# A change to a kernel

A Trainium2 kernel in Tile. Each change is traced through the code before it is run; then its result is given, and at the end why.

## The inputs

The reference program's inputs, by name, type and shape:

~~~text
L0_attn_x: float32 [2, 1024, 512]
L0_attn_Wq: float32 [512, 512]
L0_attn_bq: float32 [512]
L0_attn_Bq: float32 [16, 512]
L0_attn_Aq: float32 [512, 16]
L0_attn_Wk: float32 [512, 512]
L0_attn_bk: float32 [512]
L0_attn_Bk: float32 [16, 512]
L0_attn_Ak: float32 [512, 16]
L0_attn_Wv: float32 [512, 512]
L0_attn_bv: float32 [512]
L0_attn_Bv: float32 [16, 512]
L0_attn_Av: float32 [512, 16]
L0_attn_Wo: float32 [512, 512]
L0_attn_bo: float32 [512]
L0_attn_Bo: float32 [16, 512]
L0_attn_Ao: float32 [512, 16]
L0_ffn_Wg: float32 [512, 8]
L0_ffn_W1: float32 [8, 512, 704]
L0_ffn_W3: float32 [8, 512, 704]
L0_ffn_W2: float32 [8, 704, 512]
L0_ffn_sw1: float32 [512, 704]
L0_ffn_sw3: float32 [512, 704]
L0_ffn_sw2: float32 [704, 512]
~~~

## The kernel

This version passes the check below. Parts that the changes do not touch are left out, as marked.

~~~python
# ... lines 1 to 4 stand in the diff
from concourse.masks import make_identity
from concourse._compat import with_exitstack
F32 = mybir.dt.float32
F32R = mybir.dt.float32r
I32 = mybir.dt.int32
AF = mybir.ActivationFunctionType
ALU = mybir.AluOpType
AX = mybir.AxisListType
PSUM = bass.MemoryType.PSUM
DRAM = bass.MemoryType.DRAM
P = 128
B, L, D = 2, 1024, 512
T = B * L
NH, HD = 16, 32
NG = 4
KC = D // P
R = 16
LORA = 0.5
# ... lines 23 to 30 stand in the diff
@with_exitstack
def kernel_body(
    ctx, tc, xT, x, wT, bqk, bvo, lB, lAT, wg, w13, w2, s13, s2, out
):
    nc = tc.nc
    pe, act, dve, pool, sp = nc.tensor, nc.scalar, nc.vector, nc.gpsimd, nc.sync
    def f(ap):
        return ap.bitcast(F32)
    const = ctx.enter_context(tc.tile_pool(name="const", bufs=1, side="left"))
# ... lines 40 to 45 stand in the diff
    pool.memset(ones32, 1.0)
# ... lines 47 to 54 stand in the diff
    Qs = [stk.tile([98, 4, 512], F32R, name=f"qs{i}") for i in range(3)]
    for k_ in Ks:
        pool.memset(f(k_[96:98, :, :]), -1.0)
    qk_d = {}
    for w in range(2):
        for b in range(B):
            for g in range(NG):
                for hl in range(2):
                    qk_d[w, b, g, hl] = dram.tile([P, L], F32, name=f"qkd{w}{b}{g}{hl}")
    v_d = [dram.tile([L, D], F32, name=f"vd{b}") for b in range(B)]
    def load_k(g):
        kt = Ks[g % 2]
        for blk, hl in ((0, 0), (1, 1), (2, 0)):
            sp.dma_start(
                out=f(kt[32 * blk : 32 * blk + 32]),
                in_=qk_d[1, g // NG, g % NG, hl].rearrange("(h p) t -> p h t", p=32),
            )
    def load_q(u):
        g, qb = u // 2, u % 2
        for blk, hl in ((0, 0), (1, 0), (2, 1)):
            sp.dma_start(
                out=f(Qs[u % 3][32 * blk : 32 * blk + 32]),
                in_=qk_d[0, g // NG, g % NG, hl].rearrange("(h p) t -> p h t", p=32)[
# ... lines 78 to 87 stand in the diff
        sp.dma_start(out=lA_sb, in_=lAT)
        wh = [wp.tile([P, KC, D], F32R, name=f"wh{i}") for i in range(3)] + [wo_h]
        wl = [wp.tile([P, KC, D], F32R, name=f"wl{i}") for i in range(3)] + [wo_l]
        bv_bc = wp.tile([P, D], F32, name="bv_bc")
# ... lines 92 to 98 stand in the diff
        def prep_w(i, raws):
            for k in range(KC):
                lp = ps.tile([P, D], F32, name=f"lp{i}{k}", tag="ps")
                pe.matmul(
                    lp, lB_sb[:, i, k * P : k * P + P], lA_sb[:, i, :], start=True, stop=True
                )
                dve.scalar_tensor_tensor(raws[k], lp, LORA, raws[k], ALU.mult, ALU.add)
                act.copy(wh[i][:, k, :], raws[k])
                dve.tensor_tensor(wl[i][:, k, :], raws[k], f(wh[i][:, k, :]), ALU.subtract)
# ... lines 108 to 114 stand in the diff
                act.copy(hi, raw)
                dve.tensor_tensor(lo, raw, f(hi), ALU.subtract)
                res.append((hi, lo))
            return res
        def proj_qk(tb, xs, w, g):
            b, c0 = tb // 2, (tb % 2) * 512
            o = ps.tile([P, 512], F32, name=f"o{tb}{w}{g}", tag="ps")
            n = 0
            for k in range(KC):
                hi, lo = xs[k]
                a = wh[w][:, k, g * P : g * P + P]
                c = wl[w][:, k, g * P : g * P + P]
# ... lines 127 to 132 stand in the diff
            act.activation(oh, o, AF.Identity, bias=bias)
            dve.scalar_tensor_tensor(ol, o, bias, f(oh), ALU.add, ALU.subtract)
            sp.dma_start(out=qk_d[w, b, g, 0][:, c0 : c0 + 512], in_=f(oh))
            sp.dma_start(out=qk_d[w, b, g, 1][:, c0 : c0 + 512], in_=f(ol))
        def proj_v(tb, xs, t4):
            o = ps.tile([P, 512], F32, name=f"v{tb}{t4}", tag="ps")
            n = 0
            for k in range(KC):
                hi, lo = (z[:, t4 * P : t4 * P + P] for z in xs[k])
# ... lines 142 to 151 stand in the diff
        xs = load_x(0)
# ... lines 153 to 160 stand in the diff
                prep_w(2, load_w(2))
            for t4 in range(4):
                proj_v(tb, xs, t4)
            if tb == 0:
                prep_w(3, load_w(3))
            if tb < 3:
                xs = load_x(tb + 1)
            if tb == 1:
                load_k(0)
                load_q(0)
# ... lines 171 to 245 stand in the diff
            for pr in range(2):
                sb = big.tile([P, 2, 512], F32, name=f"st{t}_{pr}", tag="st")
                for j in range(2):
                    h = pr * 2 + j
                    pe.matmul(
                        sb[:, j, :],
                        Ks[g % 2][:, h, kc * P : kc * P + P],
                        Qs[u % 3][:, h, :],
# ... lines 254 to 263 stand in the diff
            if kc == 0:
                avs[u] = avp.tile([P, 512], F32, name=f"av{u}", tag="av")
            for h in range(4):
                pe.matmul(
                    avs[u][32 * h : 32 * h + 32, :],
                    vts[g][:, kc, 32 * h : 32 * h + 32],
                    pts[t, h // 2][:, h % 2, :],
                    start=kc == 0,
                    stop=kc == 7,
# ... lines 273 to 287 stand in the diff
            parts.append(lambda h: accs[u, h // 2][:, h % 2, :])
            for i, pf in enumerate(parts):
                for h in range(4):
                    pe.matmul(
                        sm[32 * h : 32 * h + 32, :],
                        ones32,
                        pf(h),
                        start=i == 0,
                        stop=i == len(parts) - 1,
# ... lines 297 to 303 stand in the diff
            dve.tensor_tensor(at_l[:, g % NG, cs], avt, f(at_h[:, g % NG, cs]), ALU.subtract)
        def load_v(g):
            vts[g] = ap.tile([P, 8, P], F32, name=f"vt{g}", tag="vt", bufs=2)
            sp.dma_start(
                out=vts[g],
                in_=v_d[g // NG].rearrange("(c p) d -> p c d", p=P)[
                    :, :, (g % NG) * P : (g % NG) * P + P
                ],
            )
        def load_res(b):
            for i in range(8):
                r0 = b * L + i * P
                sp.dma_start(out=x1[b][:, i, 0:D], in_=x[r0 : r0 + P, :])
                pool.tensor_tensor(x1[b][:, i, 0:D], x1[b][:, i, 0:D], bo_bc, ALU.add)
        def oproj(b, i):
            o = one.tile([P, 512], F32, name=f"op{b}{i}", tag="one")
            n = 0
            for k in range(KC):
                hi = at_h[:, k, i * P : i * P + P]
                lo = at_l[:, k, i * P : i * P + P]
                for lhs, rhs in ((hi, wo_h), (lo, wo_h), (hi, wo_l)):
                    pe.matmul(o, lhs, rhs[:, k, :], start=n == 0, stop=n == 11)
                    n += 1
            row = x1[b][:, i, 0:D]
            dve.tensor_tensor(row, o, row, ALU.add)
# ... lines 329 to 336 stand in the diff
                if u >= 1 and u + 2 < NU:
                    load_q(u + 2)
                if u % 2 == 0 and 2 <= u and u // 2 + 1 < B * NG:
                    load_k(u // 2 + 1)
                if u % 2 == 0 and u // 2 + 1 < B * NG:
                    load_v(u // 2 + 1)
                if u % 8 == 5:
# ... lines 344 to 404 stand in the diff
        nw = 1 if c == 5 else 2
        for j in range(nw):
            n = 0
            for k in range(KC):
                ws = [wt[:, q, (k * nw + j) * P : (k * nw + j) * P + P] for q in range(2)]
                for lhs, rhs in ((ws[0], xt[0]), (ws[0], xt[1]), (ws[1], xt[0])):
                    pe.matmul(
                        hp[:, j * 256 : j * 256 + 256], lhs, rhs[:, k, :],
                        start=n == 0, stop=n == 11,
                    )
                    n += 1
        hs = fr.tile([P, 2, 256], F32R, name=f"hs{e}_{blk}_{c}", tag="hs", bufs=7)
        sl = fr.tile([P, 256], F32, name=f"sl{e}_{blk}_{c}", tag="sl", bufs=2)
        if c < 5:
            act.activation(sl, hp[:, 0:256], AF.Silu)
            dve.tensor_tensor(sl, hp[:, 256:512], sl, ALU.mult)
            act.copy(hs[:, 0, :], sl)
            dve.tensor_tensor(hs[:, 1, :], sl, f(hs[:, 0, :]), ALU.subtract)
        else:
            act.activation(sl[64:128], hp[0:64, 0:256], AF.Silu)
            dve.tensor_tensor(sl[64:128], hp[64:128, 0:256], sl[64:128], ALU.mult)
            act.copy(hs[0:64, 0, :], sl[64:128])
            act.copy(hs[64:128, 1, :], sl[64:128])
            dve.tensor_tensor(
                hs[64:128, 0, :], sl[64:128], f(hs[64:128, 1, :]), ALU.subtract
            )
        return hs
    def ffn2(e, blk, hss, half):
        o = bank(f"y{e}_{blk}_{half}", "y", 2)
        cs = slice(half * P, half * P + P)
        n = 0
        for c in range(6):
            hs, wt = hss[c], wchunk[e, 6 + c]
            if c < 5:
                mm = (
                    (hs[:, 0, cs], wt[:, 0, :]),
                    (hs[:, 1, cs], wt[:, 0, :]),
                    (hs[:, 0, cs], wt[:, 1, :]),
                )
            else:
                mm = ((hs[:, 0, cs], wt[:, 0, :]), (hs[0:64, 0, cs], wt[0:64, 1, :]))
            for lhs, rhs in mm:
# ... lines 447 to 506 stand in the diff
        def t2(nm):
            return fl.tile([P, NT], F32, name=nm)
        def t1(nm):
            return fl.tile([P, E], F32, name=nm)
        def bc(a):
            return a.rearrange("p (t o) -> p t o", o=1).to_broadcast([P, NT, E])
        tt = dve.tensor_tensor
        mx, sm, gate = t2("mx"), t2("rsum"), t2("gate")
        dve.tensor_reduce(mx, lg, AX.X, ALU.max)
        ex = t3("ex")
        tt(ex, lg, bc(mx), ALU.subtract)
        act.activation(ex, ex, AF.Exp)
        dve.tensor_reduce(sm, ex, AX.X, ALU.add)
        dve.reciprocal(gate, sm)
        oh, fv = t3("oh"), t2("fv")
        tt(oh, lg, bc(mx), ALU.is_equal)
        tt(oh, oh, efirst, ALU.mult)
# ... lines 524 to 529 stand in the diff
            pe.matmul(pt_[:, : n * w], onesq, src, start=True, stop=True)
            a = fl.tile([P, n, w], F32, name=f"sca{nm}")
            c = fl.tile([P, n, w], F32, name=f"scb{nm}")
            dve.tensor_copy(a, pt_[:, : n * w].rearrange("p (t e) -> p t e", e=w))
            sh = 1
            while sh < n:
                dve.tensor_copy(c[:, :sh, :], a[:, :sh, :])
                tt(c[:, sh:, :], a[:, sh:, :], a[:, : n - sh, :], ALU.add)
                a, c = c, a
                sh *= 2
            piv = pi[:, : n * w].rearrange("p (t e) -> p t e", e=w)
            dve.tensor_copy(dst[:, 0:1, :], piv[:, 0:1, :])
# ... lines 542 to 548 stand in the diff
        dve.tensor_scalar(keep, ps1, float(CAP), None, ALU.is_le)
        tt(oh, oh, erow, ALU.mult)
        dve.tensor_reduce(flat, oh, AX.X, ALU.add)
        tt(flat, flat, ps1, ALU.add)
        for b in range(B):
            tt(
                x1[b][:, :, D : D + 1],
                gate[:, b * 8 : b * 8 + 8].rearrange("p (t o) -> p t o", o=1),
                keep[:, b * 8 : b * 8 + 8].rearrange("p (t o) -> p t o", o=1),
                ALU.mult,
# ... lines 559 to 565 stand in the diff
        dve.tensor_scalar(filled, tot[:, NT - 1, :], float(CAP), None, ALU.min)
        ca, cb = t1("ca"), t1("cb")
        dve.memset(ca[:, 0:1], 0.0)
        dve.tensor_scalar(ca[:, 1:], filled[:, : E - 1], -1.0, float(CAP), ALU.mult, ALU.add)
        sh = 1
        while sh < E:
            dve.tensor_copy(cb[:, :sh], ca[:, :sh])
            tt(cb[:, sh:], ca[:, sh:], ca[:, : E - sh], ALU.add)
# ... lines 574 to 576 left out
        tt(
            ge, bc(rank),
            ca.rearrange("p (o e) -> p o e", o=1).to_broadcast([P, NT, E]), ALU.is_gt,
        )
        tt(
            ge, ge,
            filled.rearrange("p (o e) -> p o e", o=1).to_broadcast([P, NT, E]), ALU.mult,
        )
        ds_ = t2("dslot")
        dve.tensor_reduce(ds_, ge, AX.X, ALU.add)
        tt(ds_, ds_, rank, ALU.add)
        tt(flat, flat, ds_, ALU.subtract)
        tt(flat, flat, keep, ALU.mult)
        tt(flat, flat, ds_, ALU.add)
        dve.tensor_scalar(slot_i, flat, -1.0, None, ALU.add)
        for i in range(NT):
            pool.indirect_dma_start(
                out=xd_d,
                out_offset=bass.IndirectOffsetOnAxis(ap=slot_i[:, i : i + 1], axis=0),
# ... lines 596 to 614 stand in the diff
                out_offset=bass.IndirectOffsetOnAxis(ap=slot_i[:, i : i + 1], axis=0),
# ... lines 616 to 682 stand in the diff
    import concourse.bacc as bacc
    from concourse.bass_utils import run_bass_kernel_spmd
    g = lambda n: np.asarray(inputs[n])
    a = lambda n: g("L0_attn_" + n)
    m = lambda n: g("L0_ffn_" + n)
    def pack13(w1, w3):
        w1 = w1.reshape(KC, P, H).transpose(1, 0, 2)
        w3 = w3.reshape(KC, P, H).transpose(1, 0, 2)
        cs = []
        for c in range(6):
            s = slice(c * P, min(c * P + P, H))
            cs.append(np.concatenate([w1[:, :, s], w3[:, :, s]], axis=2).reshape(P, -1))
        return np.concatenate(cs, axis=1)
    def pack2(w):
        cs = [w[c * P : c * P + P] for c in range(5)]
        cs.append(np.concatenate([w[640:], w[640:]], axis=0))
        return np.concatenate(cs, axis=1)
    x = a("x").reshape(T, D)
    arrays = {
        "xT": x.reshape(4, 512, KC, P).transpose(0, 2, 3, 1),
        "x": x,
        "wT": np.stack([a("W" + n).T.reshape(KC, P, D) for n in "qkvo"]),
# ... lines 705 to 729 left out
~~~

## The check

Each version is built for the chip and then run in the instruction-level simulator with its race detector on. The run must end, and the outputs must be finite and agree with the reference within bounds. A version can fail by a data race, a semaphore race, a deadlock, NaN or inf, wrong values, a read of memory that it has not written, or a refusal by the build. The simulator fills memory that was never written with NaN and refuses most reads of bytes that still belong to an earlier tile. Tile gives a tile its slot at its first write; tiles of one tag take their slots in the order in which the code first writes them, while other ready work may be reordered; a deadlock over slots is found when the kernel is built. The race detector takes semaphore waits and drains, with what follows from them, as order. Queue order serves between TensorE's matmuls and transposes, except in the row-tile case below; on another engine it does not order a compute instruction's write after an earlier compute instruction's read, whatever the distance. It also counts as data races, when nothing orders them, two engines on one PSUM bank and 32-partition quadrant, reads included; two matmuls from different row tiles of one tiling mode into one bank and quadrant; and two Pool instructions in which different Q7 cores both read or both write the same 16 partitions, the cores being counted from each operand's start partition. A wait on an engine's compute instruction covers its earlier compute instructions. Most reads of SBUF or PSUM bytes last written under another tensor's name are refused, padding included.

## Change 1, to the kernel above

~~~diff
--- before.py
+++ after.py
@@ -1,4 +1,5 @@
 from contextlib import ExitStack
+from itertools import cycle
 import concourse.bass as bass
 import concourse.tile as tile
 from concourse import mybir
@@ -23,8 +24,21 @@
 SCALE = HD ** -0.5
 E, CAP, H = 8, 256, 704
 EPS = 1e-5
+RSEED = 0x5F3759DF - 0x400000 + 0x40000000
 NT = T // P
 LEAD = 11
+PTB = 11
+MAN1 = {mybir.EngineType.PE}
+MAN3 = {mybir.EngineType.PE}
+DIRECT = (3, 7)
+FIN = 1
+NRM = 7
+XTB = 5
+RB = 2
+BTB = 4
+AHEAD = 5
+W2_AT = {2: (0, 1), 3: (2,), 4: (3,), 5: (4, 5)}
+MPJ, MPP = 0, 3
 W13 = 5 * 1024 + 512
 W2W = 6 * 512
 XW = D + 2
@@ -40,6 +54,8 @@
     dram = ctx.enter_context(tc.tile_pool(name="dram", bufs=1, space=DRAM))
     x1p0 = ctx.enter_context(tc.tile_pool(name="x1p0", bufs=1, side="left"))
     x1a = x1p0.tile([P, 8, XW], F32, name="x1a")
+    x1p1 = ctx.enter_context(tc.tile_pool(name="x1p1", bufs=1, side="right"))
+    x1b = x1p1.tile([P, 8, XW], F32, name="x1b")
     ident = const.tile([P, P], F32, name="ident")
     make_identity(nc, ident)
     ones32 = const.tile([P, 32], F32, name="ones32")
@@ -47,8 +63,12 @@
     bqk_sb = const.tile([P, 8], F32, name="bqk_sb")
     bo_bc = const.tile([P, D], F32, name="bo_bc")
     att_left = ExitStack()
-    wop = att_left.enter_context(tc.tile_pool(name="wop", bufs=1, side="left"))
     stk = att_left.enter_context(tc.tile_pool(name="stk", bufs=1, side="left"))
+    mp_ = att_left.enter_context(tc.tile_pool(name="mp_", bufs=2, side="left"))
+    att_right = ExitStack()
+    wop = att_right.enter_context(tc.tile_pool(name="wop", bufs=1, side="right"))
+    one_ps = ExitStack()
+    one = one_ps.enter_context(tc.tile_pool(name="one", bufs=3, space=PSUM))
     wo_h = wop.tile([P, KC, D], F32R, name="wo_h")
     wo_l = wop.tile([P, KC, D], F32R, name="wo_l")
     Ks = [stk.tile([98, 4, 1024], F32R, name=f"ks{i}") for i in range(2)]
@@ -78,10 +98,55 @@
                     :, :, qb * 512 : qb * 512 + 512
                 ],
             )
-    with ExitStack() as ph1:
+    NU = B * NG * 2
+    mts, pts, avs, accs, vts = {}, {}, {}, {}, {}
+    def s1_step(s, part=None):
+        u, j = s // 8, s % 8
+        g = u // 2
+        if j == 0 and part in (None, 0):
+            mts[u] = mp_.tile([P, 32], F32, name=f"mt{u}", tag="mt", bufs=2)
+        h = j // 2
+        for qt in (2 * (j % 2), 2 * (j % 2) + 1):
+            for kh in range(2):
+                if part not in (None, 2 * (qt % 2) + kh):
+                    continue
+                s1 = one.tile([P, 512], F32, name=f"s1_{u}_{h}_{qt}_{kh}", tag="one")
+                pe.matmul(
+                    s1,
+                    Qs[u % 3][0:96, h, qt * P : qt * P + P],
+                    Ks[g % 2][0:96, h, kh * 512 : kh * 512 + 512],
+                    start=True,
+                    stop=True,
+                )
+                c = (h * 4 + qt) * 2 + kh
+                dve.tensor_reduce(mts[u][:, c : c + 1], s1, AX.X, ALU.max)
+        if j == MPJ and part in (None, MPP) and u:
+            finish_max(u - 1)
+    def finish_max(u):
+        m2 = mp_.tile([P, 16], F32, name=f"m2_{u}", tag="m2", bufs=2)
+        dve.tensor_reduce(
+            m2, mts[u].rearrange("p (a b) -> p a b", b=2), AX.X, ALU.max
+        )
+        mp = one.tile([P, 512], F32, name=f"mp{u}", tag="one")
+        pe.transpose(mp[0:16, 0:P], m2, ident)
+        mh = mp_.tile([16, P], F32R, name=f"mh{u}", tag="mh", bufs=2)
+        ml = mp_.tile([16, P], F32R, name=f"ml{u}", tag="ml", bufs=2)
+        act.copy(mh, mp[0:16, 0:P])
+        dve.tensor_tensor(ml, mp[0:16, 0:P], f(mh), ALU.subtract)
+        for i, m_ in enumerate((mh, ml)):
+            sp.dma_start(
+                out=f(Qs[u % 3][96 + i : 97 + i, :, :]).rearrange(
+                    "o h (q t) -> o (h q) t", t=P
+                ),
+                in_=f(m_),
+            )
+    with ExitStack() as ph1, tc.manual_schedule(engines=MAN1):
         wp = ph1.enter_context(tc.tile_pool(name="wp", bufs=1, side="right"))
         sg = ph1.enter_context(tc.tile_pool(name="sg", bufs=2, side="right"))
-        ps = ph1.enter_context(tc.tile_pool(name="ps1", bufs=6, space=PSUM))
+        ps = ph1.enter_context(tc.tile_pool(name="ps1", bufs=5, space=PSUM))
+        wraw_s = cycle([x1b[:, i, 0:D] for i in range(8)])
+        xraw_s = cycle([x1a[:, i, 0:D] for i in range(4)])
+        vv_s = cycle([x1a[:, i, 0:D] for i in range(4, 8)])
         lB_sb = wp.tile([R, 4, D], F32, name="lB_sb")
         lA_sb = wp.tile([R, 4, D], F32, name="lA_sb")
         sp.dma_start(out=lB_sb, in_=lB)
@@ -92,7 +157,7 @@
         def load_w(i):
             raws = []
             for k in range(KC):
-                raw = sg.tile([P, D], F32, name=f"wraw{i}{k}", tag="wraw", bufs=4)
+                raw = next(wraw_s)
                 sp.dma_start(out=raw, in_=wT[i, k])
                 raws.append(raw)
             return raws
@@ -108,7 +173,7 @@
         def load_x(tb):
             res = []
             for k in range(KC):
-                raw = sg.tile([P, 512], F32, name=f"xraw{tb}{k}", tag="xraw", bufs=3)
+                raw = next(xraw_s)
                 sp.dma_start(out=raw, in_=xT[tb, k])
                 hi = sg.tile([P, 512], F32R, name=f"xh{tb}{k}", tag="xh", bufs=6)
                 lo = sg.tile([P, 512], F32R, name=f"xl{tb}{k}", tag="xl", bufs=6)
@@ -127,6 +192,8 @@
                 for lhs, rhs in ((a, hi), (a, lo), (c, hi)):
                     pe.matmul(o, lhs, rhs, start=n == 0, stop=n == 11)
                     n += 1
+                    if n % 6 == 0:
+                        pre_s1(tb)
             bias = bqk_sb[:, w * 4 + g : w * 4 + g + 1]
             oh = sg.tile([P, 512], F32R, name=f"oh{tb}{w}{g}", tag="oh")
             ol = sg.tile([P, 512], F32R, name=f"ol{tb}{w}{g}", tag="ol")
@@ -142,10 +209,19 @@
                 for lhs, rhs in ((hi, wh[2]), (lo, wh[2]), (hi, wl[2])):
                     pe.matmul(o, lhs, rhs[:, k, :], start=n == 0, stop=n == 11)
                     n += 1
-            vv = sg.tile([P, 512], F32, name=f"vv{tb}{t4}", tag="vv")
+                    if n % 6 == 0:
+                        pre_s1(tb)
+            vv = next(vv_s)
             dve.tensor_tensor(vv, o, bv_bc, ALU.add)
             r0 = (tb % 2) * 512 + t4 * P
             sp.dma_start(out=v_d[tb // 2][r0 : r0 + P, :], in_=vv)
+        pre = iter(range(2 * LEAD))
+        def pre_s1(tb):
+            if tb == 3:
+                for i in pre:
+                    for part in (2 * (i % 2), 2 * (i % 2) + 1):
+                        s1_step(i // 2, part)
+                    break
         r0 = load_w(0)
         sp.dma_start(out=bqk_sb, in_=bqk)
         prep_w(0, r0)
@@ -153,8 +229,8 @@
         prep_w(1, load_w(1))
         for tb in range(4):
             for g in range(NG):
-                proj_qk(tb, xs, 0, g)
-                proj_qk(tb, xs, 1, g)
+                for w in range(2):
+                    proj_qk(tb, xs, w, g)
             if tb == 0:
                 sp.dma_start(out=bv_bc, in_=bvo[0:1, :].partition_broadcast(P))
                 sp.dma_start(out=bo_bc, in_=bvo[1:2, :].partition_broadcast(P))
@@ -171,75 +247,145 @@
                 load_q(1)
                 load_k(1)
                 load_q(2)
-    x1p1 = ctx.enter_context(
-        tc.tile_pool(name="x1p1", bufs=1, side="right", reuse_waits="tile")
-    )
-    x1b = x1p1.tile([P, 8, XW], F32, name="x1b")
+    po, rt, xts = {}, {}, {}
+    NB = T // 256
+    def p3(nm, side):
+        return ctx.enter_context(tc.tile_pool(name=nm, bufs=1, side=side, reuse_waits="tile"))
+    def bank(nm, tag, bufs):
+        if po["ps"] is one:
+            tag, bufs = "one", 3
+        return po["ps"].tile([P, 512], F32, name=nm, tag=tag, bufs=bufs)
+    def new_xt(nm):
+        return (
+            po['flx'].tile([P, KC, 256], F32R, name=f"xth{nm}", tag="xth", bufs=XTB),
+            po['flx'].tile([P, KC, 256], F32R, name=f"xtl{nm}", tag="xtl", bufs=XTB),
+        )
+    def xpose(xt, half, row, nm):
+        tp = bank(f"tp{nm}_{half}", "tp", 2)
+        for k in range(KC):
+            pe.transpose(tp[:, k * P : k * P + P], row[:, k * P : k * P + P], ident)
+        cs = slice(half * P, half * P + P)
+        tv = tp.rearrange("p (k t) -> p k t", k=KC)
+        act.copy(xt[0][:, :, cs], tv)
+        dve.tensor_tensor(xt[1][:, :, cs], tv, f(xt[0][:, :, cs]), ALU.subtract)
+    def router_setup():
+        fl = po["fl"]
+        wgf = fl.tile([P, KC, E], F32, name="wgf")
+        sp.dma_start(out=wgf, in_=wg)
+        wgr = fl.tile([P, KC, 2, 2 * E], F32R, name="wgr")
+        pool.memset(f(wgr), 0.0)
+        act.copy(wgr[:, :, 0, 0:E], wgf)
+        dve.tensor_tensor(wgr[:, :, 0, E : 2 * E], wgf, f(wgr[:, :, 0, 0:E]), ALU.subtract)
+        act.copy(wgr[:, :, 1, 0:E], wgf)
+        fold = fl.tile([2 * E, E], F32, name="fold")
+        pool.memset(fold, 0.0)
+        for base in (0, -E):
+            pool.affine_select(
+                out=fold, in_=fold, compare_op=ALU.not_equal, fill=1.0,
+                base=base, pattern=[[-1, E]], channel_multiplier=1,
+            )
+        upper = fl.tile([P, P], F32, name="upper")
+        pool.memset(upper, 1.0)
+        pool.affine_select(
+            out=upper, in_=upper, compare_op=ALU.is_ge, fill=0.0,
+            base=0, pattern=[[1, P]], channel_multiplier=-1,
+        )
+        onesq = fl.tile([P, P], F32, name="onesq")
+        pool.memset(onesq, 1.0)
+        tokid = fl.tile([P, NT], I32, name="tokid")
+        pool.iota(tokid, pattern=[[P, NT]], base=0, channel_multiplier=1)
+        for b in range(B):
+            pool.tensor_copy(
+                x1[b][:, :, D + 1 : D + 2].bitcast(I32),
+                tokid[:, b * 8 : b * 8 + 8].rearrange("p (t o) -> p t o", o=1),
+            )
+        erow = fl.tile([P, NT, E], F32, name="erow")
+        efirst = fl.tile([P, NT, E], F32, name="efirst")
+        for e in range(E):
+            pool.memset(erow[:, :, e : e + 1], float(CAP * e))
+            pool.memset(efirst[:, :, e : e + 1], float(E - e))
+        lg = fl.tile([P, NT, E], F32, name="lg")
+        rt.update(wgr=wgr, fold=fold, upper=upper, onesq=onesq, erow=erow, efirst=efirst, lg=lg)
+    lss = {}
+    def logits_a(blk):
+        xt = xts[blk]
+        lp = bank(f"lg{blk}", "tp", 2)
+        n = 0
+        for k in range(KC):
+            for q in range(2):
+                pe.matmul(
+                    lp[0 : 2 * E, 0:256], rt["wgr"][:, k, q, :], xt[q][:, k, :],
+                    start=n == 0, stop=n == 7,
+                )
+                n += 1
+        lss[blk] = po["fl"].tile([2 * E, 256], F32, name=f"ls{blk}", tag="ls", bufs=2)
+        act.copy(lss[blk], lp[0 : 2 * E, 0:256])
+    def logits_b(blk):
+        lt = bank(f"lt{blk}", "tp", 2)
+        for hf in range(2):
+            pe.matmul(
+                lt[:, hf * E : hf * E + E], lss[blk][:, hf * P : hf * P + P], rt["fold"],
+                start=True, stop=True,
+            )
+        dve.tensor_copy(
+            rt["lg"][:, 2 * blk : 2 * blk + 2, :],
+            lt[:, 0 : 2 * E].rearrange("p (t e) -> p t e", e=E),
+        )
+    def prep_block(blk):
+        xts[blk] = new_xt(f"s{blk}")
+        for hf in range(2):
+            i = blk * 2 + hf
+            xpose(xts[blk], hf, x1[i // 8][:, i % 8, 0:D], f"s{blk}")
+    wchunk, wraw = {}, {}
+    def w13_load(e, c):
+        w = 512 if c == 5 else 1024
+        if e < 0:
+            raw = po["frw"].tile([P, 2, 512], F32, name=f"w13r{c}", tag="w13r", bufs=RB)
+        else:
+            n = (e * 6 + c) % 7
+            raw = x1[n // 4][:, n % 4 * 2 : n % 4 * 2 + 2, 0:D]
+        raw = raw[:, : w // 512, :]
+        src = s13 if e < 0 else w13[e]
+        sp.dma_start(
+            out=raw, in_=src[:, c * 1024 : c * 1024 + w].rearrange("p (a b) -> p a b", b=512)
+        )
+        wraw[e, c] = raw
+    def w13_split(e, c):
+        raw = wraw[e, c]
+        hl = po["frw"].tile([P, 2, 2, 512], F32R, name=f"w13s{e}_{c}", tag="w13s", bufs=6)
+        hi, lo = (hl[:, q, : raw.shape[1], :] for q in range(2))
+        act.copy(hi, raw)
+        dve.tensor_tensor(lo, raw, f(hi), ALU.subtract)
+        wchunk[e, c] = hl.rearrange("p q a b -> p q (a b)")
     x1 = (x1a, x1b)
     def layer_norm(dst, src, small, nm):
-        st = small.tile([P, 6], F32, name=f"st{nm}", tag="lnst")
-        mv = small.tile([P, 2], F32, name=f"mv{nm}", tag="lnmv")
-        sc = small.tile([P, 4], F32, name=f"sc{nm}", tag="lnsc")
+        st = small.tile([P, 6], F32, name=f"st{nm}", tag="lnst", bufs=2)
+        mv = small.tile([P, 2], F32, name=f"mv{nm}", tag="lnmv", bufs=2)
+        sc = small.tile([P, 4], F32, name=f"sc{nm}", tag="lnsc", bufs=2)
         dve.bn_stats(st, src)
         dve.bn_aggr(mv, st)
-        v, hv, rs, q = (sc[:, i : i + 1] for i in range(4))
-        dve.tensor_scalar(v, mv[:, 1:2], EPS, None, ALU.add)
-        dve.tensor_scalar(hv, v, -0.5, None, ALU.mult)
-        dve.tensor_scalar(q.bitcast(I32), v.bitcast(I32), 1, None, ALU.logical_shift_right)
+        hv, rs, q = (sc[:, i : i + 1] for i in range(3))
+        dve.tensor_scalar(hv, mv[:, 1:2], -0.5, -0.5 * EPS, ALU.mult, ALU.add)
+        dve.tensor_scalar(q.bitcast(I32), hv.bitcast(I32), 1, None, ALU.logical_shift_right)
         dve.tensor_scalar(
-            rs.bitcast(I32), q.bitcast(I32), -1.0, float(0x5F3759DF), ALU.mult, ALU.add
+            rs.bitcast(I32), q.bitcast(I32), -1.0, float(RSEED), ALU.mult, ALU.add
         )
         for _ in range(3):
             dve.scalar_tensor_tensor(q, rs, hv, rs, ALU.mult, ALU.mult)
             dve.scalar_tensor_tensor(rs, q, 1.5, rs, ALU.add, ALU.mult)
         dve.tensor_scalar(dst, src, mv[:, 0:1], rs, ALU.subtract, ALU.mult)
-    with ExitStack() as ph2:
+    ph2 = ExitStack()
+    with ph2, tc.manual_schedule(engines={mybir.EngineType.PE}):
+        ptp = att_left.enter_context(
+            tc.tile_pool(name="ptp", bufs=PTB, side="left", reuse_waits="tile")
+        )
         ap = ph2.enter_context(
             tc.tile_pool(name="ap", bufs=1, side="right", reuse_waits="tile")
         )
         big = ph2.enter_context(tc.tile_pool(name="big", bufs=2, space=PSUM, reuse_waits="tile"))
-        one = ph2.enter_context(tc.tile_pool(name="one", bufs=3, space=PSUM, reuse_waits="tile"))
         avp = ph2.enter_context(tc.tile_pool(name="avp", bufs=1, space=PSUM, reuse_waits="tile"))
         at_h = ap.tile([P, NG, L], F32R, name="at_h")
         at_l = ap.tile([P, NG, L], F32R, name="at_l")
-        NU = B * NG * 2
-        mts, pts, avs, accs, vts = {}, {}, {}, {}, {}
-        def s1_step(s):
-            u, j = s // 8, s % 8
-            g = u // 2
-            if j == 0:
-                mts[u] = ap.tile([P, 32], F32, name=f"mt{u}", tag="mt", bufs=2)
-            h = j // 2
-            for qt in (2 * (j % 2), 2 * (j % 2) + 1):
-                for kh in range(2):
-                    s1 = one.tile([P, 512], F32, name=f"s1_{u}_{h}_{qt}_{kh}", tag="one")
-                    pe.matmul(
-                        s1,
-                        Qs[u % 3][0:96, h, qt * P : qt * P + P],
-                        Ks[g % 2][0:96, h, kh * 512 : kh * 512 + 512],
-                        start=True,
-                        stop=True,
-                    )
-                    c = (h * 4 + qt) * 2 + kh
-                    dve.tensor_reduce(mts[u][:, c : c + 1], s1, AX.X, ALU.max)
-            if j == 7:
-                m2 = ap.tile([P, 16], F32, name=f"m2_{u}", tag="m2", bufs=2)
-                dve.tensor_reduce(
-                    m2, mts[u].rearrange("p (a b) -> p a b", b=2), AX.X, ALU.max
-                )
-                mp = one.tile([P, 512], F32, name=f"mp{u}", tag="one")
-                pe.transpose(mp[0:16, 0:P], m2, ident)
-                mh = ap.tile([16, P], F32R, name=f"mh{u}", tag="mh", bufs=2)
-                ml = ap.tile([16, P], F32R, name=f"ml{u}", tag="ml", bufs=2)
-                act.copy(mh, mp[0:16, 0:P])
-                dve.tensor_tensor(ml, mp[0:16, 0:P], f(mh), ALU.subtract)
-                for i, m_ in enumerate((mh, ml)):
-                    sp.dma_start(
-                        out=f(Qs[u % 3][96 + i : 97 + i, :, :]).rearrange(
-                            "o h (q t) -> o (h q) t", t=P
-                        ),
-                        in_=f(m_),
-                    )
         def st_step(t):
             u, kc = t // 8, t % 8
             g = u // 2
@@ -254,10 +400,13 @@
                         start=True,
                         stop=True,
                     )
-                pt = ap.tile([P, 2, 512], F32, name=f"pt{t}_{pr}", tag="pt", bufs=7)
+                pt = ptp.tile([P, 2, 512], F32, name=f"pt{t}_{pr}", tag="pt")
                 act.activation(pt, sb, AF.Exp, scale=SCALE)
                 pts[t, pr] = pt
-        DIRECT = (3, 7)
+                if t + LEAD < NS:
+                    s1_step(t + LEAD, pr)
+                elif t + LEAD == NS and pr:
+                    finish_max(NU - 1)
         def av_step(t):
             u, kc = t // 8, t % 8
             g = u // 2
@@ -273,15 +422,14 @@
                     skip_group_check=True,
                 )
             for pr in range(2):
-                if kc == 1:
-                    acc = ap.tile([P, 2, 512], F32, name=f"acc{u}_{pr}", tag="acc", bufs=3)
-                    pool.tensor_tensor(acc, pts[t - 1, pr], pts[t, pr], ALU.add)
-                    accs[u, pr] = acc
-                elif kc > 1 and kc not in DIRECT:
-                    pool.tensor_tensor(accs[u, pr], accs[u, pr], pts[t, pr], ALU.add)
+                if kc == 0:
+                    accs[u, pr] = pts[t, pr]
+                elif kc not in DIRECT:
+                    eng = dve if u == NU - 1 else pool
+                    eng.tensor_tensor(accs[u, pr], accs[u, pr], pts[t, pr], ALU.add)
+        fin = {}
         def finish(u):
-            g, qb = u // 2, u % 2
-            avt = ap.tile([P, 512], F32, name=f"avt{u}", tag="avt", bufs=1)
+            avt = ap.tile([P, 512], F32, name=f"avt{u}", tag="avt", bufs=2)
             act.copy(avt, avs[u])
             sm = one.tile([P, 512], F32, name=f"sm{u}", tag="one")
             parts = [lambda h, k_=k_: pts[u * 8 + k_, h // 2][:, h % 2, :] for k_ in DIRECT]
@@ -297,7 +445,24 @@
                         skip_group_check=True,
                     )
             rc = ap.tile([P, 512], F32, name=f"rc{u}", tag="rc", bufs=1)
-            dve.reciprocal(rc, sm)
+            act.copy(rc, sm)
+            sd = dram.tile([4, 512], F32, name=f"sd{u}")
+            rd = dram.tile([4, 512], F32, name=f"rd{u}")
+            sp.dma_start(out=sd, in_=rc[0:P:32, :])
+            r16 = ap.tile([P, 16], F32, name=f"r16_{u}", tag="r16", bufs=1)
+            sp.dma_start(out=r16, in_=sd.rearrange("h (j c) -> (h j) c", c=16))
+            dve.reciprocal(r16, r16)
+            sp.dma_start(out=rd.rearrange("h (j c) -> (h j) c", c=16), in_=r16)
+            rc = ap.tile([P, 512], F32, name=f"rb{u}", tag="rb", bufs=1)
+            for h in range(4):
+                sp.dma_start(
+                    out=rc[32 * h : 32 * h + 32, :],
+                    in_=rd[h : h + 1, :].partition_broadcast(32),
+                )
+            fin[u] = (avt, rc)
+        def normalize(u):
+            g, qb = u // 2, u % 2
+            avt, rc = fin[u]
             dve.tensor_tensor(avt, avt, rc, ALU.mult)
             cs = slice(qb * 512, qb * 512 + 512)
             act.copy(at_h[:, g % NG, cs], avt)
@@ -329,8 +494,6 @@
             layer_norm(row, row, ap, f"a{b}{i}")
         NS = NU * 8
         load_v(0)
-        for s in range(LEAD):
-            s1_step(s)
         for t in range(NS):
             u, k = t // 8, t % 8
             if k == 0:
@@ -344,61 +507,67 @@
                     load_res(u // 8)
             st_step(t)
             if t + LEAD < NS:
-                s1_step(t + LEAD)
+                s1_step(t + LEAD, 2)
             if t:
                 av_step(t - 1)
-            if k == 2 and u:
+            if t + LEAD < NS:
+                s1_step(t + LEAD, 3)
+            if k == FIN and u:
                 finish(u - 1)
-            if k >= 3 and u in (8, 9):
-                i = (u - 8) * 4 + k - 3
-                if k < 7:
-                    oproj(0, i)
-            if k >= 4 and u == NU - 1:
-                oproj(1, k - 4)
+            if k == NRM and u:
+                normalize(u - 1)
+            if u in (9, 10) and k < 4:
+                oproj(0, (u - 9) * 4 + k)
         av_step(NS - 1)
+        for i in range(4):
+            oproj(1, i)
         finish(NU - 1)
+        att_left.close()
+        po.update(frw=p3("frw", "left"), flx=p3("flx", "left"), fl=p3("fl", "left"), ps=one)
+        router_setup()
+        for c in range(6):
+            w13_load(-1, c)
+        for c in range(2):
+            w13_split(-1, c)
+        for blk in range(4):
+            prep_block(blk)
+            if blk:
+                logits_a(blk - 1)
+                if blk > 1:
+                    logits_b(blk - 2)
+        normalize(NU - 1)
         for i in range(4, 8):
+            w13_split(-1, i - 2)
             oproj(1, i)
-    att_left.close()
+            if i == 4:
+                logits_a(3)
+                logits_b(2)
+        logits_b(3)
+    att_right.close()
+    one_ps.close()
+    fr = p3("fr", "right")
+    ps = ctx.enter_context(tc.tile_pool(name="ps3", bufs=1, space=PSUM, reuse_waits="tile"))
+    po["ps"] = ps
+    fl = po["fl"]
+    lg, upper, onesq, erow, efirst = (rt[n] for n in ("lg", "upper", "onesq", "erow", "efirst"))
+    slot_i = fl.tile([P, NT], I32, name="slot_i")
     xd_d = dram.tile([T, XW], F32, name="xd_d")
     bs_d = dram.tile([T, D], F32, name="bs_d")
-    fl = ctx.enter_context(tc.tile_pool(name="fl", bufs=1, side="left", reuse_waits="tile"))
-    fr = ctx.enter_context(tc.tile_pool(name="fr", bufs=1, side="right", reuse_waits="tile"))
-    ps = ctx.enter_context(tc.tile_pool(name="ps3", bufs=1, space=PSUM, reuse_waits="tile"))
-    def bank(nm, tag, bufs):
-        return ps.tile([P, 512], F32, name=nm, tag=tag, bufs=bufs)
-    slot_i = fl.tile([P, NT], I32, name="slot_i")
-    wchunk = {}
-    def w13_chunk(e, c):
-        w = 512 if c == 5 else 1024
-        src = s13 if e < 0 else w13[e]
-        raw = fr.tile([P, 1024], F32, name=f"w13r{e}_{c}", tag="w13r", bufs=2)
-        sp.dma_start(out=raw[:, :w], in_=src[:, c * 1024 : c * 1024 + w])
-        hl = fr.tile([P, 2, 1024], F32R, name=f"w13s{e}_{c}", tag="w13s", bufs=6)
-        act.copy(hl[:, 0, :w], raw[:, :w])
-        dve.tensor_tensor(hl[:, 1, :w], raw[:, :w], f(hl[:, 0, :w]), ALU.subtract)
-        wchunk[e, c] = hl
-    def w2_chunk(e, c):
+    ctx.enter_context(tc.manual_schedule(engines=MAN3))
+    def w2_load(e, c):
+        if e < 0:
+            raw = fr.tile([P, 512], F32, name=f"w2r{c}", tag="bt", bufs=BTB)
+        else:
+            raw = fr.tile([P, 512], F32, name=f"w2r{e}_{c}", tag="w2r", bufs=4)
         src = s2 if e < 0 else w2[e]
-        raw = fr.tile([P, 512], F32, name=f"w2r{e}_{c}", tag="w2r", bufs=2)
         sp.dma_start(out=raw, in_=src[:, c * 512 : c * 512 + 512])
+        wraw[e, 6 + c] = raw
+    def w2_split(e, c):
+        raw = wraw[e, 6 + c]
         hl = fr.tile([P, 2, 512], F32R, name=f"w2s{e}_{c}", tag="w2s", bufs=6)
         act.copy(hl[:, 0, :], raw)
         pool.tensor_tensor(hl[:, 1, :], raw, f(hl[:, 0, :]), ALU.subtract)
         wchunk[e, 6 + c] = hl
-    def new_xt(nm):
-        return (
-            fl.tile([P, KC, 256], F32R, name=f"xth{nm}", tag="xth", bufs=6),
-            fl.tile([P, KC, 256], F32R, name=f"xtl{nm}", tag="xtl", bufs=6),
-        )
-    def xpose(xt, half, row, nm):
-        tp = bank(f"tp{nm}_{half}", "tp", 2)
-        for k in range(KC):
-            pe.transpose(tp[:, k * P : k * P + P], row[:, k * P : k * P + P], ident)
-        cs = slice(half * P, half * P + P)
-        tv = tp.rearrange("p (k t) -> p k t", k=KC)
-        act.copy(xt[0][:, :, cs], tv)
-        dve.tensor_tensor(xt[1][:, :, cs], tv, f(xt[0][:, :, cs]), ALU.subtract)
     def ffn1(e, blk, xt, c):
         hp = bank(f"h{e}_{blk}_{c}", "hp", 3)
         wt = wchunk[e, c]
@@ -447,60 +616,6 @@
                 pe.matmul(o, lhs, rhs, start=n == 0, stop=n == 16)
                 n += 1
         return o
-    wgf = fl.tile([P, KC, E], F32, name="wgf")
-    sp.dma_start(out=wgf, in_=wg)
-    wgr = fl.tile([P, KC, 2, 2 * E], F32R, name="wgr")
-    pool.memset(f(wgr), 0.0)
-    act.copy(wgr[:, :, 0, 0:E], wgf)
-    dve.tensor_tensor(wgr[:, :, 0, E : 2 * E], wgf, f(wgr[:, :, 0, 0:E]), ALU.subtract)
-    act.copy(wgr[:, :, 1, 0:E], wgf)
-    fold = fl.tile([2 * E, E], F32, name="fold")
-    pool.memset(fold, 0.0)
-    for base in (0, -E):
-        pool.affine_select(
-            out=fold, in_=fold, compare_op=ALU.not_equal, fill=1.0,
-            base=base, pattern=[[-1, E]], channel_multiplier=1,
-        )
-    upper = fl.tile([P, P], F32, name="upper")
-    pool.memset(upper, 1.0)
-    pool.affine_select(
-        out=upper, in_=upper, compare_op=ALU.is_ge, fill=0.0,
-        base=0, pattern=[[1, P]], channel_multiplier=-1,
-    )
-    onesq = fl.tile([P, P], F32, name="onesq")
-    pool.memset(onesq, 1.0)
-    tokid = fl.tile([P, NT], I32, name="tokid")
-    pool.iota(tokid, pattern=[[P, NT]], base=0, channel_multiplier=1)
-    for b in range(B):
-        pool.tensor_copy(
-            x1[b][:, :, D + 1 : D + 2].bitcast(I32),
-            tokid[:, b * 8 : b * 8 + 8].rearrange("p (t o) -> p t o", o=1),
-        )
-    erow = fl.tile([P, NT, E], F32, name="erow")
-    efirst = fl.tile([P, NT, E], F32, name="efirst")
-    for e in range(E):
-        pool.memset(erow[:, :, e : e + 1], float(CAP * e))
-        pool.memset(efirst[:, :, e : e + 1], float(E - e))
-    lg = fl.tile([P, NT, E], F32, name="lg")
-    def logits(blk, xt):
-        lp = bank(f"lg{blk}", "tp", 2)
-        n = 0
-        for k in range(KC):
-            for q in range(2):
-                pe.matmul(lp[0 : 2 * E, 0:256], wgr[:, k, q, :], xt[q][:, k, :], start=n == 0, stop=n == 7)
-                n += 1
-        ls = fl.tile([2 * E, 256], F32, name=f"ls{blk}", tag="ls", bufs=2)
-        act.copy(ls, lp[0 : 2 * E, 0:256])
-        lt = bank(f"lt{blk}", "tp", 2)
-        for hf in range(2):
-            pe.matmul(
-                lt[:, hf * E : hf * E + E], ls[:, hf * P : hf * P + P], fold,
-                start=True, stop=True,
-            )
-        dve.tensor_copy(
-            lg[:, 2 * blk : 2 * blk + 2, :],
-            lt[:, 0 : 2 * E].rearrange("p (t e) -> p t e", e=E),
-        )
     def router():
         def t3(nm):
             return fl.tile([P, NT, E], F32, name=nm, tag="r3", bufs=5)
@@ -524,6 +639,7 @@
         dve.tensor_reduce(fv, oh, AX.X, ALU.max)
         tt(oh, efirst, bc(fv), ALU.is_equal)
         def prefix(dst, src, n, w, nm):
+            yield
             pi = bank(f"pi{nm}", "tp", 2)
             pe.matmul(pi[:, : n * w], upper, src, start=True, stop=True)
             pt_ = bank(f"pt{nm}", "tp", 2)
@@ -542,7 +658,7 @@
             tt(dst[:, 1:, :], piv[:, 1:, :], a[:, : n - 1, :], ALU.add)
             return a
         pos = t3("pos")
-        tot = prefix(pos, oh.rearrange("p t e -> p (t e)"), NT, E, "o")
+        tot = yield from prefix(pos, oh.rearrange("p t e -> p (t e)"), NT, E, "o")
         tt(pos, pos, oh, ALU.mult)
         ps1, keep, flat = t2("ps1"), t2("keep"), t2("flat")
         dve.tensor_reduce(ps1, pos, AX.X, ALU.add)
@@ -559,7 +675,7 @@
             )
         drop, rank = t2("drop"), t2("rank")
         dve.tensor_scalar(drop, keep, -1.0, 1.0, ALU.mult, ALU.add)
-        prefix(
+        yield from prefix(
             rank.rearrange("p (t o) -> p t o", o=1), drop, NT, 1, "d"
         )
         filled = t1("filled")
@@ -596,19 +712,11 @@
                 in_=x1[i // 8][:, i % 8, :],
                 in_offset=None,
             )
-    NB = T // 256
-    xts = {}
-    def prep_block(blk):
-        xts[blk] = new_xt(f"s{blk}")
-        for hf in range(2):
-            i = blk * 2 + hf
-            xpose(xts[blk], hf, x1[i // 8][:, i % 8, 0:D], f"s{blk}")
-        logits(blk, xts[blk])
     def shared_out(blk, hss):
         for hf in range(2):
             i = blk * 2 + hf
             o = ffn2(-1, blk, hss, hf)
-            bt = fr.tile([P, D], F32, name=f"bt{i}", tag="bt", bufs=3)
+            bt = fr.tile([P, D], F32, name=f"bt{i}", tag="bt", bufs=BTB)
             dve.tensor_tensor(bt, o, x1[i // 8][:, i % 8, 0:D], ALU.add)
             pool.indirect_dma_start(
                 out=bs_d,
@@ -616,67 +724,84 @@
                 in_=bt,
                 in_offset=None,
             )
-    exp_in = {}
-    def load_expert(e):
-        xt = new_xt(f"e{e}")
-        rows = []
+    xrows, xte = {}, {}
+    meta = fl.tile([P, 2 * E, 2], F32, name="meta")
+    def load_rows(e):
         for hf in range(2):
             r0 = e * CAP + hf * P
-            xd = fr.tile([P, XW], F32, name=f"xd{e}{hf}", tag="xd", bufs=4)
-            sp.dma_start(out=xd, in_=xd_d[r0 : r0 + P, :])
-            xpose(xt, hf, xd[:, 0:D], f"e{e}")
-            rows.append(xd)
-        exp_in[e] = (xt, rows)
+            xd = fr.tile([P, D], F32, name=f"xd{e}{hf}", tag="xd", bufs=4)
+            sp.dma_start(out=xd, in_=xd_d[r0 : r0 + P, 0:D])
+            xrows[e, hf] = xd
+    def prep_expert(e):
+        xte[e] = new_xt(f"e{e}")
+        for hf in range(2):
+            xpose(xte[e], hf, xrows[e, hf], f"e{e}")
     def expert_out(e, hss):
         for hf in range(2):
             r0 = e * CAP + hf * P
-            xd = exp_in[e][1][hf]
-            bt = fr.tile([P, D], F32, name=f"be{e}{hf}", tag="bt", bufs=3)
+            bt = fr.tile([P, D], F32, name=f"be{e}{hf}", tag="bt", bufs=BTB)
             sp.dma_start(out=bt, in_=bs_d[r0 : r0 + P, :])
             o = ffn2(e, 0, hss, hf)
-            dve.scalar_tensor_tensor(bt, o, xd[:, D : D + 1], bt, ALU.mult, ALU.add)
+            j = 2 * e + hf
+            dve.scalar_tensor_tensor(bt, o, meta[:, j, 0:1], bt, ALU.mult, ALU.add)
             layer_norm(bt, bt, fr, f"e{e}{hf}")
             pool.indirect_dma_start(
                 out=out,
                 out_offset=bass.IndirectOffsetOnAxis(
-                    ap=xd[:, D + 1 : D + 2].bitcast(I32), axis=0
+                    ap=meta[:, j, 1:2].bitcast(I32), axis=0
                 ),
                 in_=bt,
                 in_offset=None,
             )
     for c in range(6):
-        w13_chunk(-1, c)
-    for c in range(6):
-        w2_chunk(-1, c)
-    for blk in range(NB):
-        prep_block(blk)
-    router()
+        w2_load(-1, c)
+        w2_split(-1, c)
+    sched = {
+        (0, 1): [(prep_block, 4)],
+        (0, 3): [(logits_a, 4)], (0, 4): [(logits_b, 4)],
+        (1, 1): [(prep_block, 5)], (1, 3): [(logits_a, 5)], (1, 4): [(logits_b, 5)],
+        (2, 1): [(prep_block, 6)], (2, 3): [(logits_a, 6)], (2, 4): [(logits_b, 6)],
+        (3, 1): [(prep_block, 7)], (3, 3): [(logits_a, 7)], (3, 4): [(logits_b, 7)],
+    }
+    rout = router()
+    for key in ((3, 4), (4, 0), (4, 3)):
+        sched.setdefault(key, []).append((lambda _: next(rout, None), 0))
     pend = None
-    for blk in range(NB + E):
-        shared = blk < NB
-        e = -1 if shared else blk - NB
-        if blk == NB - 1:
-            load_expert(0)
-        if not shared and e + 1 < E:
-            load_expert(e + 1)
-        xt = xts[blk] if shared else exp_in[e][0]
+    for st in range(NB + E):
+        shared = st < NB
+        e = -1 if shared else st - NB
+        nxt = e + 1 if st >= NB - 1 else None
+        xt = xts[st] if shared else xte[e]
         hss = []
         for c in range(6):
-            hss.append(ffn1(e, blk if shared else 0, xt, c))
+            hss.append(ffn1(e, st if shared else 0, xt, c))
             if c == 1 and pend:
                 pend()
-            if blk >= NB - 1 and e + 1 < E:
-                w13_chunk(e + 1, c)
+            for fn, a_ in sched.get((st, c), ()):
+                fn(a_)
+            n = (st - NB + 1) * 6 + c
+            if 0 <= n + AHEAD < E * 6:
+                w13_load(*divmod(n + AHEAD, 6))
+            if nxt is not None and nxt < E:
+                if c == 0 and nxt + 1 < E:
+                    load_rows(nxt + 1)
+                if c == 3:
+                    prep_expert(nxt)
+                w13_split(nxt, c)
+            if not shared:
+                for q in W2_AT.get(c, ()):
+                    w2_split(e, q)
+                    if e * 6 + q + 4 < E * 6:
+                        w2_load(*divmod(e * 6 + q + 4, 6))
+        if st == NB - 3:
+            sp.dma_start(out=meta, in_=xd_d[:, D : D + 2].rearrange("(j p) c -> p j c", p=P))
+            load_rows(0)
+            for q in range(4):
+                w2_load(0, q)
         if shared:
-            pend = lambda blk=blk, hss=hss: shared_out(blk, hss)
+            pend = lambda st=st, hss=hss: shared_out(st, hss)
         else:
             pend = lambda e=e, hss=hss: expert_out(e, hss)
-        if blk >= NB - 1 and e + 1 < E:
-            p0 = pend
-            def pend(p0=p0, e=e):
-                p0()
-                for c in range(6):
-                    w2_chunk(e + 1, c)
     pend()
 def kernel(**inputs):
     import numpy as np
~~~

### Trace

1. Hunks in order.
   - Constants: RSEED, PTB, MAN1, MAN3, DIRECT, FIN, NRM, XTB, RB, BTB, AHEAD, W2_AT and MPJ/MPP.
   - `x1b` moves to the front. `wop` goes right; `one` (3 PSUM banks) and `mp_` are opened before phase 1.
   - `s1_step` gains four parts, and `finish_max` is split out.
   - Phase 1: `ps1` has 5 banks, staging goes through slices of `x1a`/`x1b`, and `pre_s1` runs in tb 3.
   - Phase 2: helpers move up, `layer_norm` gets a new seed, and `ptp` has 11 bufs. Sums accumulate in place, the reciprocal goes through DRAM, and `normalize` is split out.
   - Tail of phase 2: `frw`, `flx`, `fl`, router setup and blocks 0 to 3.
   - Phase 3: `w2_load`/`w2_split`, `router` as a generator, `meta`, `load_rows`, `prep_expert`, and the `sched` dictionary with the loop over `st`.

2. PSUM banks. Phase 1 holds `one` 3 + `ps1` 5 = 8. Phase 2 holds `one` 3 + `big` 2×2 + `avp` 1 = 8. Phase 3 holds hp 3 + y 2 + tp 2 = 7, after `one_ps.close()`. The skill's PSUM page gives eight banks of 2 KiB per partition, so all three fit.

3. `pre_s1`: does it produce exactly the lead? `pre = iter(range(2 * LEAD))` gives 22 items. In tb 3, eight `proj_qk` with 12 matmuls each call it 16 times, and four `proj_v` call it 8 times, so 24 calls cover 22 items. Items 0 and 1 are s=0 parts 0,1 and 2,3. Item 17 is s=8 part 3, with u=1, j=0, so `finish_max(0)` runs. Item 21 is s=10. The loop at t=0 continues with s=11. `load_q(0..2)` and `load_k(0..1)` stand under tb 1, when batch 0 is projected. Closed.

4. `finish_max` against `st_step`. `finish_max(u)` comes at s=8(u+1), t=8u-3, and `st_step` of unit u begins at t=8u. For the last unit, `elif t + LEAD == NS and pr` fires at t=117, before t=120. Rows 96 and 97 of `Qs` are thus written before the 98-row matmul reads them.

5. `ptp` slots: can eleven hold what is live? At t=8(u+1)+1, `st_step` has allocated tiles for 8u, 8u+3, 8u+7, 8u+8 and 8u+9, two each, ten in all. `finish(u)` follows in that same trip and frees six. Ten fit in eleven.

6. `avp` has one slot, and `av_step(8u)` stands before `finish(u-1)` at k=1. Does the in-order PE block itself? The release of `av{u-1}` needs `act.copy(avt, avs[u])`. That runs on ACT and depends only on matmuls already issued, plus an `avt` slot freed by `normalize(u-3)`. ACT is outside the manual set, so the copy proceeds.

7. `at_h` reuse. `oproj(0, 0..3)` runs at u=9, k 0 to 3. `normalize(8)`, writing columns 0:512, comes at u=9, k=7. `oproj(0, 4..7)` at u=10 precedes `normalize(9)` on columns 512:1024. Batch 0 stays intact.

8. Weight staging in `x1`. `w13_load` index m writes pair m%7. Loads begin at st=6, c=1 (n=-5, m=0). Index 6 uses rows 4 and 5 of `x1b`, loaded at n=1, st=7, c=1. In that trip `pend()`, which is `shared_out(6)` reading rows 4 and 5, stands before the load. Block 7 reads rows 6 and 7, which no index uses. Index 7 reuses pair 0 at n=2, after the split of 0 at n=0. Closed.

9. `xth`/`xtl` with 5 slots: blocks 0 to 3 are made in phase 2 and block 4 at (0,1). Block 5 at (1,1) takes the slot of block 0, whose last `ffn1` was at st=0, c=5. Adequate.

10. Now `slot_i`. Who writes it, and when? `slot_i = fl.tile([P, NT], I32, name="slot_i")` creates it only. The one printed write is `dve.tensor_scalar(slot_i, flat, -1.0, None, ALU.add)` near the end of `router`. The block after `ca` with left-out lines precedes that write and only computes `rank` and `ge` inputs as far as the printed names show.

11. When does `router` reach that line? `rout = router()` creates a generator, and nothing runs yet. `for key in ((3, 4), (4, 0), (4, 3))` attaches one `next` to each key. The first `next`, at st=3, c=4, stops at the `yield` at the top of `prefix` for "o". The second, at st=4, c=0, passes it and stops in `prefix` for "d". The third, at st=4, c=3, runs to the end and writes `slot_i`.

12. Who reads `slot_i` before that? `shared_out` ends in an indirect DMA to `bs_d` with `out_offset=bass.IndirectOffsetOnAxis(ap=slot_i[:, i : i + 1], axis=0)`. Its caller: at the end of st=0, `pend = lambda st=st, hss=hss: shared_out(st, hss)`. At st=1, `if c == 1 and pend:` calls it, so `shared_out(0)` is traced with i=0 and i=1. By hand: st=2 traces blk 1, st=3 traces blk 2, and st=4, c=1 traces blk 3. All four precede (4,3). Only from blk 4, at st=5, is `slot_i` written first.

13. Could dependency tracking repair the order? Dependences follow the trace order: the eight early DMAs find no earlier writer of `slot_i`, so no read-after-write edge forms. The later DVE write instead gets a write-after-read edge on them and has to stay behind. In the passing version `router()` stood as a plain call before the block loop, so every scatter followed the write; that call is removed here. No memset of `slot_i` is printed.

14. How does it surface? The offset operand of the first scatter is a tile with no write, so it has no slot or holds unwritten bytes. The read itself is the fault, before any misplaced `bs_d` row could give wrong values. A build-time deadlock is the other form considered, as the less likely.

15. Remaining places. `meta` and `load_rows(0)` come at the end of st=5, after the scatter to `xd_d` at (4,3), so those reads follow their writes. `w2_load` for experts has 4 slots; `w2_load(0, 0..3)` at st=5 is followed by splits that free a slot before each further load. `expert_out` reads `bs_d` after all shared scatters in trace order.

16. Weighing: steps 2 to 9 and 15 close. Steps 10 to 13 leave one certain fault on every schedule: `shared_out(0)` to `shared_out(3)` take scatter offsets from `slot_i` before the router writes it. The forecast is a failure by a read of never-written memory, with a build-time deadlock as the less likely form.

Verdict before the run: it reads memory that it has not written, or goes out of bounds (chance of passing: 4 in 100).

### Result

The version read memory that it had not written, or went out of bounds.

~~~text
RuntimeError: Attempt to read data for sbuf tensor slot_i_6198 (id: 599) accessed memory that's potentially conflicting with
  - pt125_0_5661 (line 403, id: 532)
~~~

## Trying a fix

Step 12 found it: `slot_i_6198` (id 599) is the scatter offset read before `router` writes it. Its bytes still belong to `pt125_0_5661` (line 403, id 532) of `ptp`. Repair: token-order `bs_d` writes, with expert reads gathered by `meta` ids, keep the overlap without buffering early blocks.

~~~diff
--- before.py
+++ after.py
@@ -719,10 +719,5 @@
             bt = fr.tile([P, D], F32, name=f"bt{i}", tag="bt", bufs=BTB)
             dve.tensor_tensor(bt, o, x1[i // 8][:, i % 8, 0:D], ALU.add)
-            pool.indirect_dma_start(
-                out=bs_d,
-                out_offset=bass.IndirectOffsetOnAxis(ap=slot_i[:, i : i + 1], axis=0),
-                in_=bt,
-                in_offset=None,
-            )
+            sp.dma_start(out=bs_d[i * P : i * P + P, :], in_=bt)
     xrows, xte = {}, {}
     meta = fl.tile([P, 2 * E, 2], F32, name="meta")
@@ -739,9 +734,15 @@
     def expert_out(e, hss):
         for hf in range(2):
-            r0 = e * CAP + hf * P
+            j = 2 * e + hf
             bt = fr.tile([P, D], F32, name=f"be{e}{hf}", tag="bt", bufs=BTB)
-            sp.dma_start(out=bt, in_=bs_d[r0 : r0 + P, :])
+            pool.indirect_dma_start(
+                out=bt,
+                out_offset=None,
+                in_=bs_d,
+                in_offset=bass.IndirectOffsetOnAxis(
+                    ap=meta[:, j, 1:2].bitcast(I32), axis=0
+                ),
+            )
             o = ffn2(e, 0, hss, hf)
-            j = 2 * e + hf
             dve.scalar_tensor_tensor(bt, o, meta[:, j, 0:1], bt, ALU.mult, ALU.add)
             layer_norm(bt, bt, fr, f"e{e}{hf}")
~~~

`shared_out` no longer reads `slot_i`; its remaining reader, the `xd_d` scatter, follows the write. `tokid` numbers row p of tile i as i*P+p, exactly the new `bs_d` row, and `meta` carries that number for each slot. All 16 writes precede the first gather in trace order, and no storage is added. The new risks are the gather form, unused elsewhere in the printed code, and faults in the expert phase that the early stop hid. The case favours a pass. Chance of passing: 80 in 100.

The patched version passed the check.

The run confirms that the patched version is free of the read and meets every bound; it was not run on a chip. The patch cures the fault: `shared_out` needs no offset, and the early blocks keep their place before the router's end. It gives up the slot-ordered `bs_d` and its plain expert load, which becomes an indirect gather on the Pool queue. Neither hunk was run alone. The message names no reading instruction, so the scatter is inferred from the code.

## Why change 1 failed

The check's rule decides the case: most reads of bytes that still belong to an earlier tile are refused, and this read of `slot_i` was. The left-side `fl` takes space freed by `att_left.close()`, and a tile named but not yet written does not own its bytes. Before the change, `router()` was called ahead of the block loop, so Tile found the write of `slot_i` and made each scatter wait for it.

The fault would also be met on a chip (not run): the offsets would be stale or unset bits. The hang page of the Trainium skill names an invalid address as a cause of a DMA abort.

The trace in hindsight. The forecast was right, and by the real cause. Steps 10 to 12 decided it, and they hold: one printed write at (4, 3), with eight scatters traced earlier. Recounted: 24 `pre_s1` calls for 22 items, `finish_max(u)` at t = 8u - 3, ten live `ptp` tiles, and `w13_load` index 6 on rows 4 and 5 of `x1b`; all agree.

Step 10 touched left-out lines, but these stand inside `router()` and also run at (4, 3), so they could not help. Step 14 left a build-time deadlock open; the result settles that the program was built and the read refused. Step 13's dependency account was inferred, and the message fits it. No second fault showed: the patched version passed.

To carry over. When a plain call becomes a generator advanced from a schedule, find the step at which each of its outputs is written and check that every reader, deferred closures included, is traced after that step.
